# A change to a kernel

A Trainium2 kernel in raw Bass. Each change is traced through the code before it is run; then its result is given, and at the end why.

## The inputs

The reference program's inputs, by name, type and shape:

~~~text
x: float32 [4, 256, 256]
ctx_768: float32 [4, 4096, 192]
L0_xattn_Wq: float32 [256, 1024]
L0_xattn_Wk: float32 [192, 1024]
L0_xattn_Wv: float32 [192, 1024]
L0_xattn_Wo: float32 [1024, 256]
L0_xattn_bo: float32 [256]
L0_attn_q_w: float32 [256, 256]
L0_attn_k_w: float32 [256, 256]
L0_attn_v_w: float32 [256, 256]
L0_attn_Wq: float32 [16, 16, 16]
L0_attn_Wk: float32 [16, 16, 16]
L0_attn_g_w: float32 [256, 256]
L0_attn_g_b: float32 [256]
L0_attn_base_decay_logits: float32 [16, 16]
L0_attn_out_w: float32 [256, 256]
L0_attn_out_b: float32 [256]
L0_attn_ln_g: float32 [256]
L0_attn_ln_b: float32 [256]
L0_ffn_gate_w: float32 [8, 256]
L0_ffn_w1: float32 [8, 256, 256]
L0_ffn_b1: float32 [8, 256]
L0_ffn_w2: float32 [8, 256, 256]
L0_ffn_b2: float32 [8, 256]
L0_ffn_w3: float32 [8, 256, 256]
L0_ffn_b3: float32 [8, 256]
L0_ffn_sw1: float32 [512, 256]
L0_ffn_sw2: float32 [512, 256]
L0_ffn_sw3: float32 [256, 512]
~~~

## The kernel

This version passes the check below. Parts that the changes do not touch are left out, as marked.

~~~python
import concourse.bass as bass
from concourse import mybir
from contextlib import ExitStack
import math
F32 = mybir.dt.float32
F32R = mybir.dt.float32r
ALU = mybir.AluOpType
ACT = mybir.ActivationFunctionType
AX = mybir.AxisListType
P = 128
DM = 256
ROWS = 256
RT = ROWS // P
# ... lines 14 to 16 left out
DH = 64
CH = 512
# ... lines 19 to 23 left out
def cross_attention(nc, nb, top, d):
    ctx = ExitStack()
    with ctx:
        def sb(name, shape, dt=F32):
            return ctx.enter_context(nc.sbuf_tensor(name, shape, dt))
        def sem(name):
            return ctx.enter_context(nc.semaphore(name))
        x1, ident = top["x1"], top["ident"]
        NR = nb * RT
        PAIRS = nb * HEADS // 2
        C = sb("C", [P, 6, KEYS // 2], F32R)
        craw = sb("craw", [P, 3, CH])
        KH = sb("KH", [P, 2, NC, CH], F32R)
        KL = sb("KL", [P, 2, NC, CH], F32R)
        V = sb("V", [P, NC * KT, QH * DH])
        PR = sb("PR", [P, 3, 2, 2, ROWS])
        acc = sb("acc", [P, 2, 2, ROWS])
        accf = sb("accf", [P, 2, ROWS])
        wk = sb("wk", [P, 2, 6, P], F32R)
        wv = sb("wv", [P, 6, QH * DH], F32R)
# ... lines 44 to 47 left out
        amx = sb("amx", [P, 2, RT, NC])
        nmx = sb("nmx", [P, 2 * RT])
        diag = sb("diag", [P, 2 * RT, P], F32R)
# ... lines 51 to 54 left out
        zero = sb("zero", [P, 1])
        warm = sb("warm", [P, 1])
        xnT = sb("xnT_sb", [P, 2, ROWS])
        bo = acc[:, 0, 0, :]
        st6, mv, rs = sb("st6", [P, NR, 6]), sb("mv", [P, NR, 2]), sb("rs", [P, NR])
        half = lambda h: slice(h * DH, h * DH + DH)
        pr_flat = PR[:, :, :, :, :].rearrange("p a h k n -> p (a h k n)")
        nm_flat = NM[:, :, :].rearrange("p h n -> p (h n)")
        xin = PR[:, :, :, :, :].rearrange("p a h k n -> p (a h k) n")[:, 0:NR, :]
        raw = V[:, :, :].rearrange("p a n -> p (a n)")
        rawk, rawv = raw[:, 2048:4096], raw[:, 6144:8192]
        raw0k = nm_flat[:, 0:3 * P].rearrange("p (t m) -> p t m", t=3)
        raw0v = pr_flat[:, 2048:2048 + 3 * QH * DH].rearrange("p (t m) -> p t m", t=3)
        xnT_of = lambda b: (xnT[:, :, :] if b == 0 else pr_flat[:, 1536 + 512 * b:2048 + 512 * b].rearrange("p (t n) -> p t n", t=2)
                            if b < 3 else nm_flat.rearrange("p (t n) -> p t n", t=2))
        kh = KH[:, 1, :, :].rearrange("p (s c) n -> p s (c n)", s=2)
        kl = KL[:, 1, :, :].rearrange("p (s c) n -> p s (c n)", s=2)
        craw1 = raw[:, 4608:6144].rearrange("p (t n) -> p t n", t=3)
        ps = ctx.enter_context(nc.psum_tensor("ps1", [P, 8, 512], F32))
        psN, psQ, psL, psX, psB, psO = ps[:, 4, :], ps[:, 5, 0:ROWS], ps[:, 7, ROWS:2 * ROWS], ps[:, 6, :], ps[:, 6, :], ps[:, 7, 0:ROWS]
        psG = ps[:, 4:6, :]
        score_bank = lambda t, hf: 2 * ((t + hf) % 2)
        low_bank = lambda t: ps[:, 5 if t % NC == 0 else score_bank(t, 0), :]
# ... lines 78 to 83 stand in the diff
        craw_in = [sem(f"craw_in{i}") for i in range(2)]
        chi, cready = sem("chi"), sem("cready")
        wk_in = [sem(f"wk_in{i}") for i in range(2)]
        wq_in = [sem(f"wq_in{i}") for i in range(2)]
        wo_in = [sem(f"wo_in{i}") for i in range(2)]
        wv_in = sem("wv_in")
        k_ps, k_hi, k_lo = sem("k_ps"), sem("k_hi"), sem("k_lo")
        v_ps, v_sb = sem("v_ps"), sem("v_sb")
        g_ps, g_max = sem("g_ps"), sem("g_max")
        seeded, seeded_h1, s_ps, p_ready, pv_done = sem("seeded"), sem("seeded_h1"), sem("s_ps"), sem("p_ready"), sem("pv_done")
        acc_done, fold_done = sem("acc_done"), sem("fold_done")
        q_ps, q_hi, q_ready = sem("q_ps"), sem("q_hi"), sem("q_ready")
        m_ready, m_diag, nm_ps, nm_sb = sem("m_ready"), sem("m_diag"), sem("nm_ps"), sem("nm_sb")
        o_sb, l_ps, l_sb, rl_ready, ot_ready = sem("o_sb"), sem("l_ps"), sem("l_sb"), sem("rl_ready"), sem("ot_ready")
        out_ps, x_added = sem("out_ps"), sem("x_added")
        ln = norm_sems(sem, "n1")
# ... lines 100 to 110 left out
        FIRST_ROUNDS = {1: (None, 0), 2: (1, 2), 3: (3, None), 4: (None, 4), 5: (5, 6), 6: (7, 8), 7: (9, 10), 8: (11, 12), 9: (13, 14)}
        NORMED = [range(RT), range(RT, NR)]
        REFRESH = {1: 0, 3: 1, 5: 2, 7: 3}
        k_num = lambda it, job: 8 * it + 4 * job[1] + job[2]
        v_num = lambda it, job: 8 * it + job[1]
        def has_job(t, final):
            return not (final and t >= NEXT_QUAD)
        def loops(quad):
            for it in range(nb * NG):
                b, g = it // NG, it % NG
                quad(it, b, g, g == NG - 1 and b < nb - 1, it == nb * NG - 1)
        def wait_drained(eng, it, t, side):
            job = JOBS[t % PER]
            it = it - 1 if t < 0 else it
            if job[0] == "K":
# ... lines 126 to 139 stand in the diff
                    sp.dma_start(wk[half(h), slot, :, :].bitcast(F32).rearrange("p (s t) m -> p s t m", s=2), src).then_inc(wk_in[slot], 16)
            def load_wv(g):
                src = d["wv_split"][bass.ds(g, 1), :, 0:3, :].rearrange("o (s r) t m -> r (o s) t m", s=2)
                for h in range(2):
                    sp.dma_start(wv[half(h), :, :].bitcast(F32).rearrange("p (s t) m -> p s t m", s=2), src).then_inc(wv_in, 16)
            def load_wq(p, slot):
                sp.dma_start(wq[:, slot, :, :], d["wq"][bass.ds(p, 1)].rearrange("o p t m -> p (o t) m")).then_inc(wq_in[slot], 16)
            def load_wo(p, slot):
                for h in range(2):
                    sp.dma_start(wo[half(h), slot, :], d["wo"][bass.ds(p, 1), half(h), h, :].rearrange("o p m -> p (o m)")).then_inc(wo_in[slot], 16)
            def load_xnT(b):
                sp.dma_start(xnT[:], d["xnT"][bass.ds(b, 1)].rearrange("o p t n -> p (o t) n")).then_inc(xn_in, 16)
            def load_raw(src, columns, dst, landed):
                src = src.rearrange("p (t n) -> p t n", t=2)
                for h in range(2):
# ... lines 155 to 173 stand in the diff
            sp.wait_ge(wlo, 3)
            for s in range(2):
                for rows, src, dst in blocks:
# ... lines 177 to 197 stand in the diff
                of_next = lambda k: (g * 2 + k) % (HEADS // 2)
                def renew(j):
                    if j > 0:
                        sp.wait_ge(cready, b * 4 + 4 + j)
                    load_ctx(b + 1, j, craw, craw_in[0])
                if not final:
                    sp.wait_ge(k_ps, 8 * it + 4)
                    load_wk(of_next(2), 0)
                    sp.wait_ge(q_ps, 2 * it + 1)
                    load_wq(of_next(2), 0)
                if last:
                    renew(0)
                sp.wait_ge(out_ps, 2 * it + 1)
                load_wo(of_next(0), 0)
                if not final:
                    sp.wait_ge(q_ps, 2 * it + 2)
                    load_wq(of_next(3), 1)
# ... lines 215 to 217 left out
                if not final:
                    sp.wait_ge(k_ps, 8 * it + 8)
                    load_wk(of_next(3), 1)
# ... lines 221 to 228 left out
                load_wo(of_next(1), 1)
            loops(quad)
        @block.tensor
        def _(pe):
            def transpose_pair(r):
                if r >= 4:
                    pe.wait_ge(ln["t_sb"], r - 2)
                for k in range(2):
                    pe.wait_ge(ln["normed"], r + k + 1)
                    for t in range(2):
                        mm = pe.transpose(ps[:, row_bank(r), k * DM + t * P:k * DM + t * P + P], x1[:, RT + r + k, t * P:t * P + P], ident[:, :])
                    mm.then_inc(ln["t_ps"], 1)
            def project_q(slot):
                for t in range(2):
                    mm = pe.matmul(psQ, wq[:, slot, t, :], xnT[:, t, :], start=(t == 0), stop=(t == 1))
                mm.then_inc(q_ps, 1)
            PARTS = [(a, b, t) for a, b in ((0, 0), (0, 1), (1, 0)) for t in range(3)]
            def project_k(slot, j, low, high, middle, after):
                for i, (w, c, t) in enumerate(PARTS):
                    for h, out in enumerate((low, high)):
                        mm = pe.matmul(out, wk[half(h), slot, 3 * w + t, :], C[half(h), 3 * c + t, j * CH:j * CH + CH],
# ... lines 250 to 253 left out
            def project_v(v, low, high, middle, after):
                for k in range(2):
                    keys = slice((2 * v + k) * P, (2 * v + k) * P + P)
                    for i, (c, w, t) in enumerate(PARTS):
                        for h, out in enumerate((low, high)):
                            mm = pe.matmul(out[:, k * 256:k * 256 + 256], C[half(h), 3 * c + t, keys], wv[half(h), 3 * w + t, :],
# ... lines 260 to 269 left out
            def guess(pair, slot, n):
                c, t = CHUNK[n // 2], n % 2
                pe.wait_ge(k_hi, 2 * (4 * pair + job_of(c)) + side_of(c) + 1)
                for h in range(2):
                    mm = pe.matmul(ps[:, 4 + h, :], qh[half(h), slot, t * P:t * P + P], KH[half(h), slot, c, :], start=True, stop=True)
                mm.then_inc(g_ps, 1)
            def scores(slot, c, hf, first_bank):
                for k in range(2):
                    keys = slice((2 * hf + k) * P, (2 * hf + k) * P + P)
                    for keys_of, q in ((KH, qh), (KH, ql), (KL, qh)):
                        for h in range(2):
                            mm = pe.matmul(ps[:, first_bank + h, k * ROWS:k * ROWS + ROWS], keys_of[half(h), slot, c, keys],
                                           q[half(h), slot, :], start=False, stop=True, skip_group_check=True)
                mm.then_inc(s_ps, 1)
            def weighted_sum(pi, c, hf, slot, first, last):
                for k in range(2):
                    for h in range(2):
                        hd = 2 * pi + h
                        mm = pe.matmul(psO[half(h), :], V[:, c * KT + 2 * hf + k, hd * DH:hd * DH + DH], PR[:, slot, h, k, :],
# ... lines 289 to 292 left out
            def row_sums(start):
                for h in range(2):
                    mm = pe.matmul(psL[half(h), :], ones_r[:, 0:DH].bitcast(F32), accf[:, h, :], start=start, stop=True, skip_group_check=True)
                mm.then_inc(l_ps, 1)
            def project_out(slot):
                for t in range(RT):
                    mm = pe.matmul(psX[:, t * DM:t * DM + DM], Otn[:, t * P:t * P + P], wo[:, slot, :], start=True, stop=True)
                mm.then_inc(out_ps, 1)
            def first_guess(n):
                if n == 0:
                    pe.wait_ge(q_ready, 1)
                else:
                    pe.wait_ge(g_max, n)
                guess(0, 0, n)
            pe.wait_ge(c_in, 80)
            transpose_pair(0)
            for i, job in enumerate(FIRST_JOBS):
                before, mid = FIRST_ROUNDS.get(i, (None, None))
                if i == 1:
                    pe.wait_ge(ln["t_sb"], RT)
# ... lines 313 to 322 stand in the diff
                    pe.wait_ge(k_lo if done[0] == "K" else v_sb, 2 * (4 * done[1] + done[2] if done[0] == "K" else done[1]) + 2)
                if before is not None:
                    first_guess(before)
                if i == 0:
                    pe.wait_ge(wlo, 1)
                if job[0] == "K" and job[1] == 0:
                    pe.wait_ge(cready, job[2] + 1)
                if job == ("K", 1, 0):
                    pe.wait_ge(wk_in[1], 32)
                project(job, ps[:, 2 * (i % 2), :], ps[:, 6 if i % 2 == 0 else 3, :],
                        (lambda: first_guess(mid)) if mid is not None else (lambda: None))
            first_guess(15)
            pe.wait_ge(filled, 2)
            pe.wait_ge(ln["t_sb"], NR)
# ... lines 337 to 342 left out
            def quad(it, b, g, last, final):
                for t in range(PER):
# ... lines 345 to 382 left out
                    if has_job(t, final):
# ... lines 384 to 390 left out
                        if last and job[0] == "K" and job[1] == 2:
                            pe.wait_ge(cready, b * 4 + 4 + job[2] + 1)
# ... lines 393 to 420 left out
            pe.wait_ge(wo_in[0], (nb * NG + 1) * 32)
# ... lines 422 to 426 left out
            pe.wait_ge(wo_in[1], (nb * NG + 1) * 32)
# ... lines 428 to 431 left out
        def _(act):
            def root(k):
                tiles = rs[:, NORMED[k].start:NORMED[k].stop]
                act.wait_ge(ln["var"], k + 1)
                act.activation(tiles, tiles, ACT.Sqrt).then_inc(ln["sqrt"], 1)
            def copy_pair(r):
                for k in range(2):
                    act.wait_ge(ln["t_ps"], r + 2)
                    act.activation(xnT_of(r // RT)[:, :, k * P:k * P + P], ps[:, row_bank(r), k * DM:k * DM + DM].rearrange("p (t n) -> p t n", t=2),
                                   ACT.Copy).then_inc(ln["t_sb"], 1)
            def values(v, banks):
                act.wait_ge(v_ps, v + 1)
                for side in range(2):
                    k = 16 * side + 2 * v
                    act.activation(V[:, k:k + 2, :].rearrange("p a n -> p (a n)"), banks[side], ACT.Copy).then_inc(v_sb, 1)
            def context_hi(j, src):
                act.activation(C[:, 0:3, j * CH:j * CH + CH], src, ACT.Copy).then_inc(chi, 1)
            def keys_hi(slot, j, side, bank):
                act.activation(KH[:, slot, j + 4 * side, :], bank, ACT.Copy).then_inc(k_hi, 1)
            def max_diagonals():
                for i in range(2 * RT):
                    ins = act.activation(diag[:, i, :], ident[:, :], ACT.Copy, scale=nmx[:, i:i + 1])
                ins.then_inc(m_diag, 1)
# ... lines 455 to 469 stand in the diff
                    if job == ("K", 1, 0):
                        act.wait_ge(wk_st, 96)
                    act.wait_ge(k_ps, 4 * job[1] + job[2] + 1)
                    for side in range(2):
                        keys_hi(job[1], job[2], side, banks[side])
                else:
                    if job[1] == 1:
# ... lines 477 to 500 stand in the diff
            act.wait_ge(v_sb, 8)
            act.wait_ge(xst, 16 * nb)
            def quad(it, b, g, last, final):
                for t in range(PER):
                    pi, s = t // NC, t % NC
                    p, T = it * 2 + pi, it * PER + t
                    nslot = 1 - pi
                    more = not (final and pi == 1)
                    job = JOBS[t] if has_job(t, final) else None
                    banks = [score_bank(t, hf) for hf in range(2)]
                    def weights(t, hf):
                        T, bank = it * PER + t, score_bank(t, hf)
                        act.wait_ge(s_ps, 2 * T + hf + 1)
                        act.wait_ge(pv_done, T + hf + 1)
# ... lines 515 to 517 left out
                    if t == 0:
                        act.activation(warm[:], zero[:], ACT.Exp)
# ... lines 520 to 531 left out
                    if s < NC - 1:
                        act.wait_ge(nm_sb, p + 1)
                        act.wait_ge(p_ready, 2 * T + 2)
                        if s == 0:
                            act.activation(ps[:, banks[1], :].rearrange("p (k n) -> p k n", k=2),
                                           NM[:, 0:1, :].to_broadcast([P, 2, ROWS]), ACT.Copy).then_inc(seeded, 1)
# ... lines 538 to 549 left out
                    if last and t in REFRESH:
                        j = REFRESH[t]
                        act.wait_ge(craw_in[0], 192 + (b * 4 + j + 1) * 64)
# ... lines 553 to 555 left out
                        context_hi(j, craw[:, :, :])
            loops(quad)
        @block.vector
        def _(dve):
            def context_lo(j, src):
                k = slice(j * CH, j * CH + CH)
                dve.tensor_tensor(C[:, 3:6, k], src, C[:, 0:3, k].bitcast(F32), ALU.subtract).then_inc(cready, 1)
            def keys_lo(slot, j, side, bank):
                c = j + 4 * side
                dve.tensor_tensor(KL[:, slot, c, :], bank, KH[:, slot, c, :].bitcast(F32), ALU.subtract).then_inc(k_lo, 1)
# ... lines 566 to 584 left out
            def split_q(slot, pair):
                dve.wait_ge(q_ps, pair + 1)
                dve.tensor_scalar(qh[:, slot, :], psQ, float(DH) ** -0.5, None, ALU.mult).then_inc(q_hi, 1)
                dve.wait_ge(q_hi, pair + 1)
                dve.scalar_tensor_tensor(out=ql[:, slot, :], in0=psQ, scalar=float(DH) ** -0.5, in1=qh[:, slot, :].bitcast(F32),
                                         op0=ALU.mult, op1=ALU.subtract).then_inc(q_ready, 1)
# ... lines 591 to 597 left out
                dve.reciprocal(Otn[:, :], Otn[:, :]).then_inc(rl_ready, 1)
            def divide(pair):
                dve.wait_ge(rl_ready, pair + 1)
                dve.wait_ge(o_sb, pair + 1)
                dve.tensor_tensor(Otn[:, :], Ou[:, :], Otn[:, :], ALU.mult).then_inc(ot_ready, 1)
            def add_rows(slot, pair):
                dve.wait_ge(out_ps, pair + 1)
                dve.wait_ge(x_added, pair + 1)
                rows = x1[:, bass.ds(slot * RT, RT), :].rearrange("p o n -> p (o n)")
                dve.tensor_tensor(rows, psX, rows, ALU.add).then_inc(x_added, 1)
            def stats(k):
                for r in NORMED[k]:
                    dve.bn_stats(st6[:, r, :], xin[:, r, :]).then_inc(ln["stats"], 1)
                for r in NORMED[k]:
                    dve.wait_ge(ln["stats"], r + 1)
# ... lines 613 to 637 stand in the diff
                        chunk_max(0, n)
                if job == ("K", 1, 0):
                    dve.wait_ge(wv_st, 96)
                if job[0] == "K":
# ... lines 642 to 648 stand in the diff
            negate_max(0)
            dve.wait_ge(filled, 4)
            dve.wait_ge(init, 1)
            dve.wait_ge(wlo, 4)
            dve.wait_ge(v_sb, 8)
            dve.wait_ge(xst, 16 * nb)
            dve.sem_inc(x_added, 1)
            def quad(it, b, g, last, final):
                for t in range(PER):
                    pi, s = t // NC, t % NC
                    p, T = it * 2 + pi, it * PER + t
                    more = not (final and pi == 1)
                    if s == 0:
                        dve.wait_ge(pv_done, T + 2)
                        dve.wait_ge(ot_ready, p + 1)
# ... lines 664 to 688 left out
                        chunk_max(p + 1, ROUNDS[s][3])
                    if last and t - 1 in REFRESH:
                        j = REFRESH[t - 1]
                        dve.wait_ge(chi, b * 4 + 4 + j + 1)
                        context_lo(j, craw[:, :, :])
            loops(quad)
            dve.wait_ge(pv_done, PAIRS * NC + 2)
            dve.wait_ge(ot_ready, PAIRS + 1)
            copy_o()
            add_rows(nb, PAIRS)
            copy_l(PAIRS)
            invert_l(PAIRS)
            divide(PAIRS)
            add_rows(nb, PAIRS + 1)
# ... lines 703 to 715 stand in the diff
                pool.wait_ge(cready, j)
                pool.tensor_tensor(C[:, 3:6, k], src, C[:, 0:3, k].bitcast(F32), ALU.subtract).then_inc(cready, 1)
            context_lo(1, craw1)
            context_lo(2, craw[:, :, :])
# ... lines 720 to 725 stand in the diff
            pool.tensor_tensor(x1[:, RT:, :], xin, bo.unsqueeze(1).to_broadcast([P, NR, DM]), ALU.add).then_inc(init, 1)
            pool.wait_ge(init, 1)
            pool.sem_inc(acc_done, 2)
            pool.sem_inc(fold_done, 1)
            def quad(it, b, g, last, final):
                for t in range(PER):
                    pi, s = t // NC, t % NC
                    p, T = it * 2 + pi, it * PER + t
                    flat = lambda a: a.rearrange("p h k n -> p (h k n)")
                    for hf in range(2):
                        pool.wait_ge(p_ready, 2 * T + hf + 1)
                        if s == 0 and hf == 0:
                            pool.wait_ge(fold_done, p + 1)
                            pool.tensor_tensor(flat(acc[:, :, :, :]), flat(PR[:, pr_slot(t, hf), :, :, :]),
                                               zero[:, 0:1].to_broadcast([P, 4 * ROWS]), ALU.add).then_inc(acc_done, 1)
# ... lines 741 to 748 left out
def norm_sems(sem, name):
    return {k: sem(f"{name}_{k}") for k in ("stats", "mean", "var", "sqrt", "rstd", "normed", "t_ps", "t_sb")}
def tail(nc, nb, top, d, out):
    ctx = ExitStack()
    with ctx:
        def sb(name, shape, dt=F32):
            return ctx.enter_context(nc.sbuf_tensor(name, shape, dt))
        def sem(name):
            return ctx.enter_context(nc.semaphore(name))
        x1, ident = top["x1"], top["ident"]
        NR, W, HR, E = nb * RT, 512, 4, 8
        NX = 2 * E
        u = sb("u", [P, NR, DM])
        seq, sely, dl, dec, gb = sb("seq", [P, W]), sb("sely", [P, 4, 32]), sb("dl", [P, 2]), sb("dec", [P, 2]), sb("gb", [P, 2])
        gw, iota, sw12, sw3 = sb("gw", [P, 2, E]), sb("iota", [P, E]), sb("sw12", [P, 2, 2, W]), sb("sw3", [P, 4, DM])
        be = sb("be", [P, E, 3, 2])
# ... lines 765 to 773 left out
        norm_tiles = lambda x: (sb("st6" + x, [P, NR, 6]), sb("mv" + x, [P, NR, 2]), sb("rs" + x, [P, NR]))
        st_a, st_b, st_c = norm_tiles("a"), norm_tiles("b"), norm_tiles("c")
        def room(*tensors):
            with ExitStack() as part:
                return [part.enter_context(nc.sbuf_tensor(*t)) for t in tensors]
# ... lines 779 to 793 left out
        ps = ctx.enter_context(nc.psum_tensor("ps2", [P, 8, 512], F32))
        w_in, r_in, sel_in, ow_in = sem("w_in"), sem("r_in"), sem("sel_in"), sem("ow_in")
        sw_in, g_in, s3_in, be_in = sem("sw_in"), sem("g_in"), sem("s3_in"), sem("be_in")
        we_in, wl_in, bc_in = [sem(f"we_in{i}") for i in range(3)], [sem(f"wl_in{i}") for i in range(3)], [sem(f"bc_in{i}") for i in range(2)]
        na, nc4 = norm_sems(sem, "na"), norm_sems(sem, "nc")
        nbb = {k: sem(f"nb_{k}") for k in ("stats", "mean", "var", "sqrt", "rstd")}
        pr_ps, ropes, r_ps, qr_ready, gate_ready, kk_ready = (sem(x) for x in ("pr_ps", "ropes", "r_ps", "qr_ready", "gate_ready", "kk_ready"))
        vhi, vlo, dec_ready, dect_ready, sel_ready = (sem(x) for x in ("vhi", "vlo", "dec_ready", "dect_ready", "sel_ready"))
        vb_ps, kv_ready, m_done, qm_ready, y_ps, y_sb = (sem(x) for x in ("vb_ps", "kv_ready", "m_done", "qm_ready", "y_ps", "y_sb"))
        o_ps, h_added, scaled, ub, lnb, x_done = sem("o_ps"), sem("h_added"), sem("scaled"), sem("ub"), sem("lnb"), sem("x_done")
        lg_ps, chain, ex, wm_ready, wm_ps, wm_sb, wm_out = (sem(x) for x in ("lg_ps", "chain", "ex", "wm_ready", "wm_ps", "wm_sb", "wm_out"))
        z_ps, z_silu, z_ready, zo_ps, zo_added = sem("z_ps"), sem("z_silu"), sem("z_ready"), sem("zo_ps"), sem("zo_added")
        h_ps, t1_ready, h_ready, x3_ps, t3_ready, t3m_ready, x2_ps, xy_ready, y_ready = (sem("e_" + x) for x in (
            "h_ps", "t1_ready", "h_ready", "x3_ps", "t3_ready", "t3m_ready", "x2_ps", "xy_ready", "y_ready"))
        wt_hi, wt_lo, hh_ready, hl_ready, w_hi, w_lo = (sem(x) for x in ("wt_hi", "wt_lo", "hh_ready", "hl_ready", "w_hi", "w_lo"))
        y_zero, f_ps, f_ready, stored = sem("y_zero"), sem("f_ps"), sem("f_ready"), sem("stored")
# ... lines 810 to 812 left out
        x_pair = lambda hf, i: x1[:, RT + HR * hf + 2 * i:RT + HR * hf + 2 * i + 2, :].rearrange("p r n -> p (r n)")
# ... lines 814 to 833 left out
        block = ctx.enter_context(nc.Block())
        @block.sync
        def _(sp):
# ... lines 837 to 851 left out
            def load_expert(X, landed):
                sp.dma_start(raw(X), d["we"][expert_of(X)].rearrange("p a t n -> p (a t) n")).then_inc(landed, 16)
# ... lines 854 to 870 left out
            for X in range(E):
                if X == 6:
                    sp.wait_ge(x_done, NR)
# ... lines 874 to 897 left out
        def _(pe):
            def transposes(s, hf, src, bank):
                for r in rows(hf):
                    pe.wait_ge(s["normed"], r + 1)
                    for t in range(2):
                        mm = pe.transpose(ps[:, bank(r), (r % 2) * DM + t * P:(r % 2) * DM + t * P + P], src[:, r, t * P:t * P + P], ident[:, :])
# ... lines 904 to 963 left out
            def logits(hf):
                pe.wait_ge(nc4["t_sb"], HR * hf + HR)
# ... lines 966 to 970 left out
            def routes(hf):
                pe.wait_ge(wm_ready, hf + 1)
                for r in range(HR):
                    mm = pe.transpose(ps[0:2 * E, 3, r * P:r * P + P], wm[:, r, :], ident[:, :])
# ... lines 975 to 993 left out
            def product(X, a, m, src, src_split, bank):
                if X < E:
                    passes = [(raw(X), src, t) for t in range(2)]
# ... lines 997 to 1033 left out
            def rows_of_y(hf, i):
# ... lines 1035 to 1038 left out
                for r in range(2):
                    for t in range(2):
                        mm = pe.transpose(ps[:, bank, r * DM + t * P:r * DM + t * P + P], yacc[hf][:, t, (2 * i + r) * P:(2 * i + r) * P + P], ident[:, :])
                mm.then_inc(f_ps, 1)
            transposes(na, 0, u, lambda r: 6 + r % HR // 2)
            pe.wait_ge(na["t_sb"], HR)
# ... lines 1045 to 1054 left out
            for n in range(3):
                for s in range(STEPS):
                    step(STEPS * n + s)
                    if n == 1 and s == 0:
                        pe.wait_ge(na["t_sb"], 2 * HR)
# ... lines 1060 to 1143 left out
        def _(act):
            def root(s, hf, rs):
                act.wait_ge(s["var"], hf + 1)
                act.activation(rs[:, HR * hf:HR * hf + HR], rs[:, HR * hf:HR * hf + HR], ACT.Sqrt).then_inc(s["sqrt"], 1)
            def columns(s, hf, bank, dst):
                for r in rows(hf):
                    act.wait_ge(s["t_ps"], r - r % 2 + 2)
                    act.activation(dst[:, :, r % HR * P:r % HR * P + P],
                                   ps[:, bank(r), (r % 2) * DM:(r % 2) * DM + DM].rearrange("p (t n) -> p t n", t=2), ACT.Copy).then_inc(s["t_sb"], 1)
# ... lines 1153 to 1158 left out
            def values_hi(n):
# ... lines 1160 to 1162 left out
                act.activation(vh[:, n % 2, :], ps[:, 7, :], ACT.Copy).then_inc(vhi, 1)
            def queries(n):
# ... lines 1165 to 1167 left out
                act.activation(qr[:, n % 2, :], ps[:, 4, :], ACT.Copy).then_inc(qr_ready, 1)
            def copy_y(n):
                act.wait_ge(y_ps, 4 * n + 4)
                act.activation(yT[:, n // 2, n % 2, :], ps[:, 2, :], ACT.Copy).then_inc(y_sb, 1)
# ... lines 1172 to 1174 left out
            def copy_routes(hf):
                act.wait_ge(wm_ps, hf + 1)
                act.activation(wmT[:, hf, :], ps[0:2 * E, 3, :], ACT.Copy).then_inc(wm_sb, 1)
# ... lines 1178 to 1183 left out
            def hidden(X):
# ... lines 1185 to 1187 left out
                if X >= E:
                    for m in range(2):
# ... lines 1190 to 1192 left out
                        act.activation(hTs[:, 0, m, :], hT[:, X % 2, m, :], ACT.Copy).then_inc(hh_ready, 1)
            def weights_hi(X):
# ... lines 1195 to 1197 left out
                act.activation(hi_of(X), raw(X), ACT.Copy).then_inc(w_hi, 1)
            root(na, 0, st_a[2])
# ... lines 1200 to 1206 left out
            act.activation(selvr[:, :, :], selv, ACT.Copy).then_inc(sel_ready, 1)
# ... lines 1208 to 1210 left out
            root(na, 1, st_a[2])
# ... lines 1212 to 1218 left out
            root(nbb, 0, st_b[2])
            queries(3)
            root(nc4, 0, st_c[2])
# ... lines 1222 to 1235 left out
            root(nbb, 1, st_b[2])
            weights_hi(8)
            hidden(6)
            root(nc4, 1, st_c[2])
            columns(nc4, 1, lambda r: wt_bank(1, r), wT[1])
            act.wait_ge(nc4["t_sb"], 2 * HR)
            act.activation(wTs[:, 0, :, :], wT[1][:, :, :], ACT.Copy).then_inc(wt_hi, 1)
# ... lines 1243 to 1257 left out
        def _(dve):
            def norm_stats(s, hf, src, tiles):
                st6, mv, rs = tiles
                for r in rows(hf):
                    dve.bn_stats(st6[:, r, :], src(r)).then_inc(s["stats"], 1)
                for r in rows(hf):
                    dve.wait_ge(s["stats"], r + 1)
                    dve.bn_aggr(mv[:, r, :], st6[:, r, :]).then_inc(s["mean"], 1)
                dve.wait_ge(s["mean"], HR * hf + HR)
                dve.tensor_scalar(rs[:, HR * hf:HR * hf + HR], mv[:, HR * hf:HR * hf + HR, 1], EPS, None, ALU.add).then_inc(s["var"], 1)
            def norm_root(s, hf, tiles):
                rs = tiles[2][:, HR * hf:HR * hf + HR]
                dve.wait_ge(s["sqrt"], hf + 1)
                dve.reciprocal(rs, rs).then_inc(s["rstd"], 1)
                dve.wait_ge(s["rstd"], hf + 1)
            def norm_apply(s, hf, src, tiles):
                norm_root(s, hf, tiles)
                for r in rows(hf):
                    dve.tensor_scalar(u[:, r, :], src(r), tiles[1][:, r, 0:1], tiles[2][:, r:r + 1], ALU.subtract, ALU.mult).then_inc(s["normed"], 1)
            row = lambda r: x1[:, RT + r, :]
            def rotate(n, i):
# ... lines 1279 to 1281 left out
                dve.tensor_tensor(t1[:, i, :], ps[:, 4 + i, :], rope[:, 0, :], ALU.mult).then_inc(ropes, 1)
                dve.tensor_tensor(t2[:, i, :], ps[:, 4 + i, :], rope[:, 1, :], ALU.mult).then_inc(ropes, 1)
            def values_lo(n):
                dve.wait_ge(vhi, n + 1)
                dve.tensor_tensor(vl[:, n % 2, :], ps[:, 7, :], vh[:, n % 2, :].bitcast(F32), ALU.subtract).then_inc(vlo, 1)
            def keys(n):
# ... lines 1288 to 1291 left out
                dve.scalar_tensor_tensor(out=kk[:, n % 2, :], in0=ps[:, 5, :], scalar=0.25, in1=gate[:, :],
                                         op0=ALU.mult, op1=ALU.mult).then_inc(kk_ready, 1)
            def step(J):
# ... lines 1295 to 1299 left out
                dve.tensor_tensor(ps[:, J % 2, :], ps[:, J % 2, :], kk[:, g, :], ALU.mult).then_inc(kv_ready, 1)
# ... lines 1301 to 1303 left out
                dve.tensor_tensor_scan(M[:, J % 2, :], dect[:, g, :], ps[:, J % 2, :], 0.0, ALU.mult, ALU.add).then_inc(m_done, 1)
# ... lines 1305 to 1309 left out
            def scale_rows(hf):
                norm_root(nbb, hf, st_b)
                for r in rows(hf):
                    dve.scalar_tensor_tensor(out=u[:, r, :], in0=u[:, r, :], scalar=st_b[1][:, r, 0:1], in1=vecs[:, 1, :],
                                             op0=ALU.subtract, op1=ALU.mult).then_inc(scaled, 1)
            def add_rows(hf):
                dve.wait_ge(lnb, HR * hf + HR)
                for r in rows(hf):
                    dve.wait_ge(scaled, r + 1)
                    dve.scalar_tensor_tensor(out=row(r), in0=u[:, r, :], scalar=st_b[2][:, r:r + 1], in1=row(r),
                                             op0=ALU.mult, op1=ALU.add).then_inc(x_done, 1)
# ... lines 1321 to 1326 left out
            def below_max(hf):
# ... lines 1328 to 1330 left out
                link(dve.tensor_tensor(lg[:, :, :], scores, by_row(mx), ALU.subtract))
            def best_two(hf):
# ... lines 1333 to 1335 left out
                link(dve.tensor_tensor(lg[:, :, :], lg[:, :, :], by_row(sm), ALU.mult))
# ... lines 1337 to 1340 left out
                for k in range(2):
                    link(dve.tensor_reduce(mx[:, :], score[:, :, :], AX.X, ALU.max))
                    link(dve.tensor_tensor(hot[:, :, :], score[:, :, :], by_row(mx), ALU.is_ge))
                    link(dve.scalar_tensor_tensor(out=cand[:, :, :], in0=hot[:, :, :], scalar=-float(E), in1=order, op0=ALU.mult, op1=ALU.add))
# ... lines 1345 to 1347 left out
                    if k == 0:
                        link(dve.scalar_tensor_tensor(out=sc2[:, :, :], in0=one, scalar=-4.0, in1=lg[:, :, :], op0=ALU.mult, op1=ALU.add))
                        score = sc2
                link(dve.tensor_tensor(wm[:, :, E:2 * E], wm[:, :, E:2 * E], hot[:, :, :], ALU.add))
                dve.tensor_tensor(wm[:, :, 0:E], wm[:, :, E:2 * E], lg[:, :, :], ALU.mult).then_inc(wm_ready, 1)
            def shared_product(hf, m):
# ... lines 1354 to 1358 left out
                dve.tensor_tensor(zT[:, m, :], ps[:, z_bank(hf, 2 * m + 1), :], zs[:, n % 2, :], ALU.mult).then_inc(z_ready, 1)
# ... lines 1360 to 1362 left out
            def weigh_first(X):
# ... lines 1364 to 1368 left out
                for m in range(2):
                    dve.wait_ge(h_ps, 2 * X + m + 1)
                    dve.tensor_tensor(hT[:, X % 2, m, :], ps[:, op_bank(op_index[1, X], m), :], bc[:, X % 2, 0, :], ALU.mult).then_inc(t1_ready, 1)
            def weigh_third(X):
                for m in range(2):
                    dve.wait_ge(x3_ps, 2 * X + m + 1)
                    bank = ps[:, op_bank(op_index[3, X], m), :]
                    dve.tensor_tensor(bank, bank, bc[:, X % 2, 0, :], ALU.mult).then_inc(t3_ready, 1)
            def mask_third(X):
                if X >= 2:
                    dve.wait_ge(y_ready, 2 * (X - 2) + 2)
                for m in range(2):
                    dve.wait_ge(t3_ready, 2 * X + m + 1)
                    dve.scalar_tensor_tensor(out=t3[:, X % 2, m, :], in0=ps[:, op_bank(op_index[3, X], m), :], scalar=be[:, expert_of(X), 2, m:m + 1],
                                             in1=bc[:, X % 2, 1, :], op0=ALU.add, op1=ALU.mult).then_inc(t3m_ready, 1)
            def second_by_third(X):
                for m in range(2):
                    dve.wait_ge(x2_ps, 2 * X + m + 1)
                    dve.wait_ge(t3m_ready, 2 * X + m + 1)
                    dve.scalar_tensor_tensor(out=t3[:, X % 2, m, :], in0=ps[:, op_bank(op_index[2, X], m), :], scalar=be[:, expert_of(X), 1, m:m + 1],
                                             in1=t3[:, X % 2, m, :], op0=ALU.add, op1=ALU.mult).then_inc(xy_ready, 1)
            def weights_lo(X):
                dve.wait_ge(w_hi, X - E + 1)
                dve.tensor_tensor(lo_of(X), raw(X), hi_of(X).bitcast(F32), ALU.subtract).then_inc(w_lo, 1)
# ... lines 1393 to 1400 left out
            for g in range(2):
                dve.tensor_scalar(dect[:, g, :], seq[:, :], dec[:, g:g + 1], None, ALU.mult).then_inc(dect_ready, 1)
# ... lines 1403 to 1478 left out
            dve.tensor_tensor(wTs[:, 1, :, :], wT[1][:, :, :], wTs[:, 0, :, :].bitcast(F32), ALU.subtract).then_inc(wt_lo, 1)
# ... lines 1480 to 1508 left out
        def _(pool):
            def step(J):
# ... lines 1511 to 1516 left out
                pool.tensor_tensor(qm[:, J % 8, :], M[:, J % 2, :], qr[:, n % 2, :], ALU.mult).then_inc(qm_ready, 1)
            def biases(i):
# ... lines 1519 to 1522 left out
                else:
                    pool.tensor_tensor(x1[:, RT + r, :], x1[:, RT + r, :], vecs[:, 2, :], ALU.add).then_inc(lnb, 1)
# ... lines 1525 to 1533 left out
            def hidden_lo(X):
                for m in range(2):
                    pool.wait_ge(hh_ready, 2 * (X - E) + m + 1)
                    pool.tensor_tensor(hTs[:, 1, m, :], hT[:, X % 2, m, :], hTs[:, 0, m, :].bitcast(F32), ALU.subtract).then_inc(hl_ready, 1)
# ... lines 1538 to 1548 left out
            for X in range(4, E):
                add_to_y(X)
                if X == 5:
                    pool.wait_ge(x_done, NR)
# ... lines 1553 to 1558 left out
def build(nc, nb, d, x1_out):
    top_ctx = ExitStack()
    with top_ctx:
        def sb(name, shape, dt=F32):
            return top_ctx.enter_context(nc.sbuf_tensor(name, shape, dt))
        x1 = sb("x1", [P, (nb + 1) * RT, DM])
        top = dict(x1=x1, ident=sb("ident_sb", [P, P]))
        cross_attention(nc, nb, top, d)
        tail(nc, nb, top, d, x1_out)
NB = 4
SCRATCH = {"xnT": (NB, P, 2, ROWS), "wk_split": (HEADS // 2, P, 4, P), "wv_split": (NG, P, 4, QH * DH), "wm_rows": (16, NB * ROWS)}
def layout(I, nb):
# ... lines 1571 to 1574 left out
    x, ctx = I["x"][:nb], I["ctx_768"][:nb]
    A["x"] = x.reshape(nb * RT, P, DM).transpose(1, 0, 2)
    t = ctx.transpose(0, 2, 1)
    c = np.stack([t[:, :P], np.concatenate([t[:, P:], t[:, P:]], 1)], 2)
    A["ctx"] = c.reshape(nb, P, 2, NC, CH).transpose(0, 3, 1, 2, 4)
    rows = lambda W: np.stack([W[:P], np.concatenate([W[P:], W[P:]], 0)], 1)
    A["wk"] = rows(I["L0_xattn_Wk"]).reshape(P, 2048)
    A["wv"] = rows(I["L0_xattn_Wv"]).reshape(P, 2048)
    A["wq"] = I["L0_xattn_Wq"].reshape(2, P, HEADS // 2, P).transpose(2, 1, 0, 3)
    wo = I["L0_xattn_Wo"].reshape(HEADS // 2, 2, 1, DH, DM)
    A["wo"] = rep(wo, (HEADS // 2, 2, 2, DH, DM)).reshape(HEADS // 2, 2, P, DM).transpose(0, 2, 1, 3)
    A["bo"] = rep(I["L0_xattn_bo"], (P, DM))
    A["ident"] = np.eye(P, dtype=np.float32)
# ... lines 1588 to 1619 left out
def kernel(**inputs):
# ... lines 1621 to 1627 left out
    out = nc.dram_tensor("out_0", (P, NB * RT, DM), F32, kind="ExternalOutput").ap()
# ... lines 1629 to 1631 left out
~~~

## The check

Each version is built for the chip and then run in the instruction-level simulator with its race detector on. The run must end, and the outputs must be finite and agree with the reference within bounds. A version can fail by a data race, a semaphore race, a deadlock, NaN or inf, wrong values, a read of memory that it has not written, or a refusal by the build. The simulator fills memory that was never written with NaN and refuses most reads of bytes that still belong to an earlier tile.

## Change 1, to the kernel above

~~~diff
--- before.py
+++ after.py
@@ -78,6 +78,7 @@
         pr_slot = lambda t, hf: 2 if hf else t % 2
         row_bank = lambda r: [1, 7][r // 2 % 2]
         x_in, xs_in, c_in, w0v_in = sem("x_in"), sem("xs_in"), sem("c_in"), sem("w0v_in")
+        zeroed = sem("zeroed")
         wkraw_in, wvraw_in, wk_st, wv_st = sem("wkraw_in"), sem("wvraw_in"), sem("wk_st"), sem("wv_st")
         whi, wlo, xst, xn_in = sem("whi"), sem("wlo"), sem("xst"), sem("xn_in")
         init, filled = sem("init"), sem("filled")
@@ -126,14 +127,17 @@
                 eng.wait_ge(k_lo, 2 * k_num(it, job) + side + 1)
             else:
                 eng.wait_ge(v_sb, 2 * v_num(it, job) + side + 1)
+        def context_parts(b, j, h, dst):
+            src = d["ctx"][bass.ds(b, 1), j + 4 * h]
+            return [(dst[half(h), 0:2, :], src[:, 0:DH, :, :].rearrange("o p t n -> p (o t) n")),
+                    (dst[half(h), 2:3, :], src[:, DH:P, 0:1, :].rearrange("o p t n -> p (o t) n"))]
         block = ctx.enter_context(nc.Block())
         @block.sync
         def _(sp):
             def load_ctx(b, j, dst, landed):
                 for h in range(2):
-                    src = d["ctx"][bass.ds(b, 1), j + 4 * h]
-                    sp.dma_start(dst[half(h), 0:2, :], src[:, 0:DH, :, :].rearrange("o p t n -> p (o t) n")).then_inc(landed, 16)
-                    sp.dma_start(dst[half(h), 2:3, :], src[:, DH:P, 0:1, :].rearrange("o p t n -> p (o t) n")).then_inc(landed, 16)
+                    for to, src in context_parts(b, j, h, dst):
+                        sp.dma_start(to, src).then_inc(landed, 16)
             def load_wk(p, slot):
                 src = d["wk_split"][bass.ds(p, 1), :, 0:3, :].rearrange("o (s r) t m -> r (o s) t m", s=2)
                 for h in range(2):
@@ -155,19 +159,18 @@
                     sp.dma_start(dst[half(h), 0:2, :], src[0:DH, :, 0:columns]).then_inc(landed, 16)
                     sp.dma_start(dst[half(h), 2:3, :], src[DH:P, 0:1, 0:columns]).then_inc(landed, 16)
             sp.dma_start(xin[:, 0:RT, :], d["x"][:, 0:RT, :]).then_inc(x_in, 16)
-            sp.dma_start(ident[:], d["ident"]).then_inc(c_in, 16)
             load_raw(d["wk"], P, raw0k, c_in)
-            load_ctx(0, 0, craw, craw_in[0])
             load_wq(0, 0)
-            sp.dma_start(xin[:, RT:NR, :], d["x"][:, RT:NR, :]).then_inc(xs_in, 16)
             load_raw(d["wv"], QH * DH, raw0v, w0v_in)
             load_ctx(0, 1, craw1, craw_in[1])
-            sp.dma_start(rawk, d["wk"]).then_inc(wkraw_in, 16)
             sp.wait_ge(cready, 1)
             load_ctx(0, 2, craw, craw_in[0])
+            sp.dma_start(rawk, d["wk"]).then_inc(wkraw_in, 16)
             sp.dma_start(rawv, d["wv"]).then_inc(wvraw_in, 16)
+            load_wq(1, 1)
             sp.dma_start(bo, d["bo"]).then_inc(xst, 16)
-            load_wq(1, 1)
+            sp.wait_ge(cready, 3)
+            load_ctx(0, 3, craw, craw_in[0])
             blocks = [(slice(0, DH), slice(0, 2), slice(0, 2)), (slice(DH, P), slice(0, 1), slice(2, 3))]
             wks = kh.bitcast(F32).rearrange("p s (t h m) -> p s t h m", t=2, h=HEADS // 2)
             wvs = kl.bitcast(F32).rearrange("p s (t g m) -> p s t g m", t=2, g=NG)
@@ -177,21 +180,19 @@
                     for i in range(dst.stop - dst.start):
                         sp.dma_start(d["wk_split"][:, s * DH:s * DH + DH, dst.start + i, :].rearrange("h p m -> p h m"),
                                      wks[rows, s, src.start + i, :, :]).then_inc(wk_st, 16)
-            sp.wait_ge(ln["t_sb"], NR)
-            for b in range(1, nb):
-                sp.dma_start(d["xnT"][b], xnT_of(b)).then_inc(xst, 16)
-            sp.wait_ge(cready, 3)
-            load_ctx(0, 3, craw, craw_in[0])
-            load_wo(0, 0)
-            load_wo(1, 1)
-            sp.wait_ge(wk_st, 96)
-            load_wk(1, 1)
             sp.wait_ge(wlo, 4)
             for s in range(2):
                 for rows, src, dst in blocks:
                     for i in range(dst.stop - dst.start):
                         sp.dma_start(d["wv_split"][:, s * DH:s * DH + DH, dst.start + i, :].rearrange("g p m -> p g m"),
                                      wvs[rows, s, src.start + i, :, :]).then_inc(wv_st, 16)
+            sp.wait_ge(wk_st, 96)
+            load_wk(1, 1)
+            load_wo(0, 0)
+            load_wo(1, 1)
+            sp.wait_ge(ln["t_sb"], NR)
+            for b in range(1, nb):
+                sp.dma_start(d["xnT"][b], xnT_of(b)).then_inc(xst, 16)
             sp.wait_ge(wv_st, 96)
             sp.wait_ge(xst, 16 * nb)
             def quad(it, b, g, last, final):
@@ -313,10 +314,10 @@
                     pe.wait_ge(wq_in[0], 16)
                     project_q(0)
                     pe.wait_ge(wlo, 2)
-                if i == 2:
+                if i == 5:
                     transpose_pair(2)
                     transpose_pair(4)
-                if i == 4:
+                if i == 6:
                     transpose_pair(6)
                 if i >= 2:
                     done = FIRST_JOBS[i - 2]
@@ -455,15 +456,23 @@
             def seed(first_bank, row):
                 act.activation(ps[:, first_bank:first_bank + 2, :].rearrange("p h (k n) -> p h k n", k=2),
                                row.unsqueeze(2).to_broadcast([P, 2, 2, ROWS]), ACT.Copy).then_inc(seeded, 1)
+            act.dma_start(ident[:], d["ident"]).then_inc(c_in, 16)
+            for h in range(2):
+                for to, src in context_parts(0, 0, h, craw):
+                    act.dma_start(to, src).then_inc(craw_in[0], 16)
+            act.wait_ge(zeroed, 1)
+            act.activation(warm[:], zero[:], ACT.Sqrt)
+            root(0)
             act.wait_ge(c_in, 80)
             act.activation(wk[:, 0, 0:3, :], raw0k, ACT.Copy).then_inc(whi, 1)
-            root(0)
             act.wait_ge(craw_in[0], 64)
             context_hi(0, craw[:, :, :])
             copy_pair(0)
             act.wait_ge(w0v_in, 64)
             act.activation(wv[:, 0:3, :], raw0v, ACT.Copy).then_inc(whi, 1)
             root(1)
+            act.wait_ge(craw_in[1], 64)
+            context_hi(1, craw1)
             for i, job in enumerate(FIRST_JOBS):
                 banks = [ps[:, 2 * (i % 2), :], ps[:, 6 if i % 2 == 0 else 3, :]]
                 if job[0] == "K":
@@ -477,24 +486,21 @@
                         act.wait_ge(cready, 2)
                     values(job[1], banks)
                 if i == 0:
-                    act.wait_ge(craw_in[1], 64)
-                    context_hi(1, craw1)
+                    act.wait_ge(craw_in[0], 128)
+                    context_hi(2, craw[:, :, :])
                     act.wait_ge(wkraw_in, 16)
                     act.activation(kh[:, 0, :], rawk, ACT.Copy).then_inc(whi, 1)
                 if i == 1:
-                    act.wait_ge(craw_in[0], 128)
-                    context_hi(2, craw[:, :, :])
+                    act.wait_ge(wvraw_in, 16)
+                    act.activation(kl[:, 0, :], rawv, ACT.Copy).then_inc(whi, 1)
+                if i == 4:
+                    act.wait_ge(craw_in[0], 192)
+                    context_hi(3, craw[:, :, :])
                     act.wait_ge(wlo, 2)
                     copy_pair(2)
                     copy_pair(4)
-                if i == 2:
-                    act.wait_ge(wvraw_in, 16)
-                    act.activation(kl[:, 0, :], rawv, ACT.Copy).then_inc(whi, 1)
-                if i == 3:
+                if i == 5:
                     copy_pair(6)
-                if i == 4:
-                    act.wait_ge(craw_in[0], 192)
-                    context_hi(3, craw[:, :, :])
             act.wait_ge(m_ready, 1)
             max_diagonals()
             act.wait_ge(k_lo, 12)
@@ -613,25 +619,25 @@
                     dve.bn_aggr(mv[:, r, :], st6[:, r, :]).then_inc(ln["mean"], 1)
                 dve.wait_ge(ln["mean"], NORMED[k].stop)
                 dve.tensor_scalar(rs[:, NORMED[k].start:NORMED[k].stop], mv[:, NORMED[k].start:NORMED[k].stop, 1], EPS, None, ALU.add).then_inc(ln["var"], 1)
-            def normed(k):
+            def inverse_root(k):
                 tiles = rs[:, NORMED[k].start:NORMED[k].stop]
                 dve.wait_ge(ln["sqrt"], k + 1)
                 dve.reciprocal(tiles, tiles).then_inc(ln["rstd"], 1)
-                dve.wait_ge(ln["rstd"], k + 1)
-                for r in NORMED[k]:
-                    dve.tensor_scalar(x1[:, RT + r, :], xin[:, r, :], mv[:, r, 0:1], rs[:, r:r + 1], ALU.subtract, ALU.mult).then_inc(ln["normed"], 1)
             dve.wait_ge(x_in, 16)
             stats(0)
+            inverse_root(0)
+            dve.wait_ge(ln["rstd"], 1)
+            for r in NORMED[0]:
+                dve.tensor_scalar(x1[:, RT + r, :], xin[:, r, :], mv[:, r, 0:1], rs[:, r:r + 1], ALU.subtract, ALU.mult).then_inc(ln["normed"], 1)
             dve.wait_ge(whi, 1)
             dve.tensor_tensor(wk[:, 0, 3:6, :], raw0k, wk[:, 0, 0:3, :].bitcast(F32), ALU.subtract).then_inc(wlo, 1)
-            normed(0)
             dve.wait_ge(chi, 1)
             context_lo(0, craw[:, :, :])
             dve.wait_ge(xs_in, 16)
             stats(1)
             dve.wait_ge(whi, 2)
             dve.tensor_tensor(wv[:, 3:6, :], raw0v, wv[:, 0:3, :].bitcast(F32), ALU.subtract).then_inc(wlo, 1)
-            normed(1)
+            inverse_root(1)
             for i, job in enumerate(FIRST_JOBS):
                 for n in FIRST_ROUNDS.get(i, ()):
                     if n is not None:
@@ -642,7 +648,7 @@
                     drain(0, job, [ps[:, 2 * (i % 2), :], ps[:, 6 if i % 2 == 0 else 3, :]])
                 if i == 0:
                     split_q(0, 0)
-                if i == 1:
+                if i == 2:
                     dve.wait_ge(whi, 3)
                     dve.tensor_tensor(kh[:, 1, :], rawk, kh[:, 0, :].bitcast(F32), ALU.subtract).then_inc(wlo, 1)
             chunk_max(0, 15)
@@ -703,13 +709,15 @@
             dve.wait_ge(x_added, PAIRS + 3)
         @block.gpsimd
         def _(pool):
-            pool.memset(zero[:], 0.0)
+            pool.memset(zero[:], 0.0).then_inc(zeroed, 1)
             pool.memset(accf[:, :, :], 1.0)
             pool.memset(Otn[:, :], 0.0).then_inc(ot_ready, 1)
             pool.memset(x1[:, 0:RT, :], 0.0).then_inc(filled, 1)
             pool.memset(ones_r[:, :].bitcast(F32), 1.0).then_inc(filled, 1)
             pool.wait_ge(filled, 2)
             pool.sem_inc(filled, 2)
+            pool.wait_ge(c_in, 16)
+            pool.dma_start(xin[:, RT:NR, :], d["x"][:, RT:NR, :]).then_inc(xs_in, 16)
             def context_lo(j, src):
                 k = slice(j * CH, j * CH + CH)
                 pool.wait_ge(chi, j + 1)
@@ -720,6 +728,9 @@
             pool.wait_ge(whi, 4)
             pool.wait_ge(wlo, 3)
             pool.tensor_tensor(kl[:, 1, :], rawv, kl[:, 0, :].bitcast(F32), ALU.subtract).then_inc(wlo, 1)
+            pool.wait_ge(ln["rstd"], 2)
+            for r in NORMED[1]:
+                pool.tensor_scalar(x1[:, RT + r, :], xin[:, r, :], mv[:, r, 0:1], rs[:, r:r + 1], ALU.subtract, ALU.mult).then_inc(ln["normed"], 1)
             context_lo(3, craw[:, :, :])
             pool.wait_ge(ln["t_ps"], NR)
             pool.wait_ge(xst, 16 * nb)
~~~

### Trace

1. The hunks, in order.
- `zeroed` is a new semaphore.
- `context_parts` factors out the DMA pairs of `load_ctx`; the slices are unchanged.
- SP prologue: `ident`, chunk 0 of the context and the second part of `xin` leave SP. `rawk`, `load_wq(1, 1)` and `load_ctx(0, 3, …)` are reordered, and the `wv_split` stores, `load_wk(1, 1)`, `load_wo` and the `xnT` stores are regrouped.
- PE: transposes 2 and 4 move from i==2 to i==5, and transpose 6 from i==4 to i==6 (banks 1 and 7).
- ACT: gains DMAs into `ident` and `craw`, plus a Sqrt warm-up. `root(0)`, `context_hi` 1, 2 and 3, the `kl` copy and the `copy_pair` calls move.
- DVE: `normed(k)` becomes `inverse_root(k)`; the tiles of `NORMED[0]` stay on DVE. The `kh` low part moves to i==2.
- Pool: `zeroed` increment, a wait on `c_in` with a DMA into `xin[:, RT:NR, :]`, and a normalisation of `NORMED[1]`.

2. `zeroed`: Pool's memset of `zero` increments it to 1, and ACT waits for 1 before `act.activation(warm[:], zero[:], ACT.Sqrt)`. `warm` has only ACT writers in the printed lines. There is one producer and one value, so this closes on the wait.

3. Chunk buffers. `craw` gets chunk 0 from four ACT DMAs, 64 on `craw_in[0]`, and ACT waits for 64. SP reloads it only after `cready` 1, which DVE's `context_lo(0, …)` gives after `chi` 1. Chunk 2 brings the count to 128. Chunk 3 follows `cready` 3, given by Pool's `context_lo(2, …)`, and brings it to 192. Each wait takes the full total of all DMAs issued so far, and the next batch is held behind the reader. `craw1` is separate (`raw[:, 4608:6144]`). The value job with v=1 overwrites columns 4608 to 5120, behind ACT's `cready` 2 wait.

4. Does the normalisation on Pool read settled data? It waits for `ln["rstd"]` 2, given by DVE's second reciprocal. Before that, DVE waited for `xs_in` 16, ran `stats(1)`, waited for the means and for `sqrt` 2. So `xin`, `mv` and `rs` are all settled. `normed` goes 1, 2 on DVE and then 3 to 8 on Pool. DVE's two come before its second `rstd` increment, and the Trainium skill calls the VectorE queue strict FIFO, so the two producers do not mix. The operands are SBUF only, which GpSimd may access.

5. `xin` occupies `PR` columns 0 to 2047. `xnT_of(1)` starts at 2048, over `raw0v`; ACT takes `wlo` 2 before `copy_pair(2)`, so DVE's reading of `raw0v` is finished. `xnT_of(3)` lies over `raw0k` in `NM`, whose last reader gave `wlo` 1. No overlap is left open.

6. Is there a cycle in the first jobs?
- Start: ACT `root(0)` needs `var` 1, which needs only `x_in`. DVE then gets `sqrt` 1 and gives `normed` 1 and 2. PE's `transpose_pair(0)` feeds `copy_pair(0)`. `root(1)` needs `xs_in`; DVE reaches `stats(1)` after `chi` 1, which ACT gives earlier.
- i=0 to 2: ACT gives `chi` 3 and `whi` 3 after job 0, and `whi` 4 after job 1. DVE gives `wlo` 3 after job 2, Pool `wlo` 4, then `normed` 3 to 8.
- i=4 and 5: ACT waits for `craw_in[0]` 192, which SP loads after `cready` 3, and then for `t_ps` 4 and 6. PE produces these at the head of i=5. Pool's `normed` values do not need job 5.
- i=5 and 6: `copy_pair(6)` needs `t_ps` 8. PE gives it at the head of i=6 after `t_sb` 4, which ACT gave at i=4.
- SP: `wlo` 3, `wlo` 4, `wk_st` 96 and `load_wk(1, 1)` do not depend on job ("K", 1, 0). The order of `FIRST_JOBS` is left out, but `chi` 4 comes after job 4 on ACT as printed on both sides of the diff. No cycle shows in the printed lines.

7. PSUM banks at the moved transposes. `row_bank` gives 1, 7, 1, 7 for r = 0, 2, 4, 6. Projections use banks 0, 2, 3 and 6, guesses 4 and 5, and `psQ` bank 5. Reuse of bank 1 by r=4 waits for `t_sb` 2, and reuse of bank 7 by r=6 waits for `t_sb` 4. Both are closed by `pe.wait_ge(ln["t_sb"], r - 2)`.

8. Store regrouping. `wk_st` reaches 6 × 16 = 96 and `wv_st` 96. `xst` is 16 from `bo` plus 3 × 16, or 64 = 16 × 4. Those waits are for totals, so completion order does not matter to them.

9. Now the new Pool wait: `pool.wait_ge(c_in, 16)`. Who increments `c_in`? ACT's `act.dma_start(ident[:], d["ident"]).then_inc(c_in, 16)` gives 16. SP's `load_raw(d["wk"], P, raw0k, c_in)` issues two DMAs per half, four in all, for 64. The total of 80 matches the two `c_in` waits for 80 on PE and ACT. So five DMAs on two issuing engines are in flight together, none waiting for another.

10. Which of them meets 16? Is `ident` ordered first? It heads the ACT queue, while SP issues the raw loads right after one `x` load, with no wait between the queues. The Trainium skill's DMA page says completion is not FIFO even per issuing engine, and that DMAs in flight sharing one semaphore can fill each other's count. So 16 can be `ident` complete, any one raw piece complete, or a mixture of early engine increments from several. No printed line distinguishes them, and the remaining increments arrive unordered with the wait.

11. Does it harm data? The gated DMA writes `xin[:, RT:NR, :]` in `PR`, which has no earlier user, and reads `d["x"]`. The wait looks like a throttle on bandwidth, so values would still be right. It is nevertheless a wait that different increments can meet, which the check counts as a failure of its own. Every other DMA wait changed by this diff is for a full total.

12. Weighing. Data order, banks, slots and progress close on the printed waits. The one open place is `pool.wait_ge(c_in, 16)` against five unordered increments of 16. It is present on every schedule and met early in Pool's stream. The forecast is a semaphore race there; the residual doubt is whether the detector objects to a partial wait that guards no data.

Verdict before the run: it fails with a semaphore race (chance of passing: 22 in 100).

### Result

The version failed with a semaphore race.

~~~text
SemaphoreRace: Pool (I-27367) waits for semaphore $102 c_in >= 16, which can be met by Activation (I-20437) (incremented it to 16) and also by SP (I-55) (incremented it to 64): on hardware the wait may pass after either.
~~~

## Trying a fix

Steps 9 and 10 found it: Pool (I-27367) waits for `c_in` >= 16. Activation's `ident` load (I-20437) took it to 16; SP's I-55, one of four raw loads, took it to 64. The repair counts all five loads, 80, as PE and ACT do.

~~~diff
--- before.py
+++ after.py
@@ -717,5 +717,5 @@
             pool.wait_ge(filled, 2)
             pool.sem_inc(filled, 2)
-            pool.wait_ge(c_in, 16)
+            pool.wait_ge(c_in, 80)
             pool.dma_start(xin[:, RT:NR, :], d["x"][:, RT:NR, :]).then_inc(xs_in, 16)
             def context_lo(j, src):
~~~

At 80 the wait needs every increment of `c_in`: 16 from Activation and 4 × 16 from SP, with none left over to race. All five loads are issued before their engines wait for Pool, so no cycle arises. The second `xin` load stays on Pool, still gated, and `xs_in` comes later. The main risk is a fault hidden behind this message, such as the split production of `normed` or a left-out line. Chance of passing: 85 in 100.

The patched version passed the check.

The run confirms that a wait for 80 ends the race and that no second fault shows in the simulator; the patched version was not run on a chip. The patch cures the fault but orders more than the data need: the second `xin` load gives up its overlap with the four raw loads. A semaphore of its own for the `ident` load would keep the gate narrower. The hunks had no run of their own.

## Why change 1 failed

The rule is in the message: a wait that either of two unordered increments can meet is refused. The DMA page of the Trainium skill supports it, since DMAs in flight that share a semaphore can fill each other's count. Before the change SP issued the second `xin` load with no wait in front, and both printed waits on `c_in` took the full 80.

On a chip the early pass would likely be harmless (not run). The gated DMA fills `xin[:, RT:NR, :]` from `d["x"]`, neither of which `c_in` protects, and its readers are held by `xs_in`. Only the DMA's start time would vary.

The trace in hindsight. The forecast was right. Steps 9 and 10 decided it, and they hold. Step 6 rests partly on left-out lines, since the order of `FIRST_JOBS` is not printed. Step 11's "looks like a throttle on bandwidth" is a guess about intent. The doubt left in step 12, whether the detector objects to a partial wait that guards no data, is settled: it does. The patched version, which differs only in this wait, passed, so the doubt about a cycle in step 6 is settled for the simulator.

To carry over. When a change adds a wait on an existing semaphore, list every increment of it, from whichever engine or queue, the same queue included. An increment that the wait does not count is safe when it is ordered after the wait, or after the increments that the wait counts. If it is ordered after neither and can help meet the wait before all the counted increments have landed, the wait races even if it guards no data.
